# A change to a kernel

A Trainium2 kernel in Tile. Each change is traced through the code before it is run; then its result is given, and at the end why.

## The inputs

From the reference program:

~~~python
kernel_name = 'mk_perceiver_d1_seqx_r2_7116a6'
~~~

The reference program's inputs, by name, type and shape:

~~~text
x: float32 [1, 512, 512]
ctx_1024: float32 [1, 8192, 512]
L0_xattn_gamma_x: float32 [512]
L0_xattn_beta_x: float32 [512]
L0_xattn_gamma_l: float32 [512]
L0_xattn_beta_l: float32 [512]
L0_xattn_Wq: float32 [512, 512]
L0_xattn_Wkv: float32 [512, 1024]
L0_xattn_Wo: float32 [512, 512]
L0_attn_Wq: float32 [8, 512, 512]
L0_attn_bq: float32 [8, 512]
L0_attn_Wk: float32 [8, 512, 512]
L0_attn_bk: float32 [8, 512]
L0_attn_Wv: float32 [8, 512, 512]
L0_attn_bv: float32 [8, 512]
L0_attn_Wo: float32 [8, 512, 512]
L0_attn_bo: float32 [8, 512]
L0_attn_ln1_s: float32 [8, 512]
L0_attn_ln1_b: float32 [8, 512]
L0_attn_Wf1: float32 [8, 512, 2048]
L0_attn_bf1: float32 [8, 2048]
L0_attn_Wf2: float32 [8, 2048, 512]
L0_attn_bf2: float32 [8, 512]
L0_attn_ln2_s: float32 [8, 512]
L0_attn_ln2_b: float32 [8, 512]
L0_ffn_controller: float32 [512, 16, 4]
L0_ffn_f1: float32 [512, 16, 4, 64]
L0_ffn_f2: float32 [16, 4, 64, 512]
L0_ffn_bias: float32 [16, 4, 64]
~~~

## The kernel

This version passes the check below.

~~~python
from contextlib import ExitStack, nullcontext
import concourse.bass as bass
import concourse.tile as tile
from concourse import mybir
from concourse._compat import with_exitstack
from concourse.masks import make_identity
F32 = mybir.dt.float32
I32 = mybir.dt.int32
AF = mybir.ActivationFunctionType
ALU = mybir.AluOpType
AX = mybir.AxisListType
PSUM = bass.MemoryType.PSUM
DRAM = bass.MemoryType.DRAM
P = 128
D = 512
DC = D // P
T = 512
TT = T // P
CTX = 8192
BLK = 512
NBLK = CTX // BLK
SPT = 4
NT = NBLK // SPT
NCHUNK = (CTX + T) // P
HD = 64
NPAIR = 4
NL = 8
DFF = 2048
NF = DFF // P
GS = 16
NG = T // GS
NES = 64
SCALE = HD**-0.5
C_GX, C_BX, C_GL, C_BL = 0, 4, 8, 12
C_BQ, C_BK, C_BV = 16, 48, 80
C_BF1 = 112
C_EB = C_BF1 + NL * NF
C_S1, C_B1, C_S2, C_B2 = (C_EB + NES // 2 + i * NL * DC for i in range(4))
NCOL = C_B2 + NL * DC
R_BO, R_S1, R_B1, R_BF2, R_S2, R_B2 = range(6)
K_MASK, K_GM, K_TIE, K_PICK = 0, 512, 520, 536
NSQ = NES * (P // GS) // P
NC = K_PICK
NK = NC + NSQ * P
@with_exitstack
def perceiver_kernel(
    ctx: ExitStack, tc: tile.TileContext, x, cx, wq_x, wkv_x, wo_x, wq, wk, wv, wo, wf1, wf2,
    ctrl, f1, f2, cols, rows, consts, trig, out,
):
    nc = tc.nc
    def pool(name, bufs, space=None, stack=ctx, **kw):
        if space is not None:
            kw["space"] = space
        return stack.enter_context(tc.tile_pool(name=name, bufs=bufs, **kw))
    cpool = pool("const", 1)
    res = pool("res", 1)
    small = pool("small", 4)
    BIGW = DC * 512
    def big_tile(p, name):
        return p.tile([P, BIGW], F32, tag="big", name=name)
    ident = cpool.tile([P, P], F32, name="ident")
    make_identity(nc, ident)
    x_sb = res.tile([P, TT, D], F32, name="x_sb")
    col = cpool.tile([P, NCOL], F32, name="col")
    def stt(eng, out, a, c, b, op0, op1):
        if eng is nc.vector:
            return eng.scalar_tensor_tensor(out, a, c, b, op0, op1)
        eng.tensor_scalar(out, a, c, None, op0)
        return eng.tensor_tensor(out, out, b, op1)
    latest = [None]
    def rsqrt_of(var, n, eps, eng=nc.vector):
        ve = small.tile([P, n], F32, tag=f"ve{n}", name="ve")
        eng.tensor_scalar(ve, var, eps, None, ALU.add)
        vh = small.tile([P, n], F32, tag=f"vh{n}", name="vh")
        eng.tensor_scalar(vh, ve, -0.5, None, ALU.mult)
        yg = small.tile([P, n], I32, tag=f"yg{n}", name="yg")
        eng.tensor_scalar(yg, ve.bitcast(I32), -0.5, float(0x5F3759DF), ALU.mult, ALU.add)
        y = yg.bitcast(F32)
        for _ in range(3):
            t = small.tile([P, n], F32, tag=f"nt{n}", name="nt")
            if n == 1:
                stt(eng, t, y, y, vh, ALU.mult, ALU.mult)
            else:
                eng.tensor_tensor(t, y, y, ALU.mult)
                eng.tensor_tensor(t, t, vh, ALU.mult)
            y2 = small.tile([P, n], F32, tag=f"ny{n}", name="ny")
            latest[0] = stt(eng, y2, t, 1.5, y, ALU.add, ALU.mult)
            y = y2
        return y
    def moments(src, n):
        mv = small.tile([P, n, 2], F32, tag=f"mv{n}", name="mv")
        for i in range(n):
            st = small.tile([P, 6], F32, tag="st", name="st")
            nc.vector.bn_stats(st, src[:, i, :])
            nc.vector.bn_aggr(mv[:, i, :], st)
        return mv
    def normalize(dst, src, n, eps, roots=None):
        mv, r = roots or (moments(src, n), None)
        if r is None:
            r = rsqrt_of(mv[:, :, 1], n, eps)
        for i in range(n):
            last = nc.vector.tensor_scalar(
                dst[:, i, :], src[:, i, :], mv[:, i, 0:1], r[:, i : i + 1], ALU.subtract, ALU.mult
            )
        return last
    def weights(p, src, name, queue=nc.sync):
        w = big_tile(p, name)[:, : DC * 512].rearrange("p (c f) -> p c f", c=DC)
        queue.dma_start(out=w, in_=src.rearrange("(c p) f -> p c f", p=P))
        return w
    xa = ExitStack()
    wpool = pool("x_w", 1, stack=xa)
    tmp = pool("x_tmp", 1, stack=xa)
    xnp = pool("x_feat", 4, stack=xa)
    cbp = pool("x_rows", 4, stack=xa)
    xpool = pool("xattn", 1, stack=xa)
    kvp = pool("x_kv", 27, stack=xa)
    sp = pool("x_s", 18, stack=xa)
    ps_s = pool("ps_s", 5, PSUM, stack=xa)
    ps_m = pool("ps_m", 1, PSUM, stack=xa)
    ps_o = pool("ps_o", 1, PSUM, stack=xa)
    xa.enter_context(tc.manual_schedule(engines={nc.tensor.engine}))
    def rows_tile(name):
        return cbp.tile([P, D], F32, tag="rows", name=name)
    def kv_tile(name):
        return kvp.tile([P, BLK], F32, tag="kv", name=name)
    def bank(name, shape=None):
        return ps_s.tile(shape or [P, BLK], F32, tag="s", name=name)
    loaded = [None]
    def load_rows(tiles, src, engines=(nc.sync,)):
        for t, dst in enumerate(tiles):
            loaded[0] = engines[t % len(engines)].dma_start(out=dst, in_=src[t * P : (t + 1) * P, :])
    mvs, roots = {}, {}
    behind, copied, newest = [None, None], [None], [None, None]
    def queued(behind_of):
        return tc.issue_after(behind_of[0].ins) if behind_of[0] else nullcontext()
    def moments_of(b, t):
        if t == 0:
            mvs[b] = small.tile([P, TT, 2], F32, tag="mvx", name="mvx")
        st = small.tile([P, 6], F32, tag="st", name="st")
        with queued(behind):
            nc.vector.bn_stats(st, rows_of[b][t])
            nc.vector.bn_aggr(mvs[b][:, t, :], st)
    def roots_of(b):
        eng = nc.gpsimd if b > 2 else nc.vector
        with queued(behind):
            r = rsqrt_of(mvs[b][:, :, 1], TT, 1e-5, eng)
        n = small.tile([P, TT], F32, tag="nmr", name="nmr")
        stt(eng, n, mvs[b][:, :, 0], -1.0, r, ALU.mult, ALU.mult)
        roots[b] = r, n
    def centre(b, t):
        src = rows_of[b][t]
        r, n = roots[b]
        if b == 1 and t % 2:
            nc.vector.tensor_scalar(src, src, r[:, t : t + 1], n[:, t : t + 1], ALU.mult, ALU.add)
            return
        with queued(copied):
            nc.scalar.activation(src, src, AF.Identity, bias=n[:, t : t + 1], scale=r[:, t : t + 1])
    def normalizing(b):
        yield from ((1 + t // 2, moments_of, b, t) for t in range(TT))
        yield (3, roots_of, b)
        yield from ((6 + t // 2, centre, b, t) for t in range(TT))
    wkv = wpool.tile([P, 2, DC, D], F32, tag="wkv", name="wkv")
    ones = cpool.tile([P, HD], F32, name="ones")
    nc.gpsimd.memset(ones, 1.0)
    qT = xpool.tile([P, NPAIR, T], F32, tag="qT", name="qT")
    oT = [xpool.tile([P, 2, T], F32, tag=f"oT{p}", name=f"oT{p}") for p in range(2)]
    oT += [x_sb[:, 2 * i : 2 * i + 2, :] for i in range(2)]
    H2 = HD // 2
    k_sb, v_sb, xT, part, rows_of, trigs = {}, {}, {}, {}, {}, {}
    def transpose_rows(b, dc, gcol, bcol):
        tiles = rows_of[b]
        pt = bank("pt")
        for t in range(TT):
            nc.tensor.transpose(pt[:, t * P : (t + 1) * P], tiles[t][:, dc * P : (dc + 1) * P], ident)
        xT[b, dc] = xnp.tile([P, BLK], F32, tag="xn", name="xn")
        scale, shift = (col[:, c + dc : c + dc + 1] for c in (gcol, bcol))
        if b == 1 and dc % 2:
            nc.vector.tensor_scalar(xT[b, dc], pt, scale, shift, ALU.mult, ALU.add)
        else:
            nc.scalar.activation(xT[b, dc], pt, AF.Identity, bias=shift, scale=scale)
    def keys_of(b, j):
        pk = bank("pk")
        for dc in range(DC):
            nc.tensor.matmul(
                pk, wkv[:, 0, dc, j * P : (j + 1) * P], xT[b, dc], start=(dc == 0), stop=(dc == DC - 1)
            )
        half = j % 2
        if half == 0:
            for c in ("cos0", "sin0", "sin1", "cos1"):
                part[c] = tmp.tile([P, BLK], F32, tag=c, name=c)
        if b == 0:
            nc.scalar.copy(part["cos" + str(half)], pk)
        else:
            for i, c in enumerate(("cos", "sin")):
                nc.vector.tensor_tensor(part[c + str(half)], pk, trigs[b][:, i, :], ALU.mult)
        if half == 0:
            return
        lo, hi = part["cos0"], part["cos1"]
        if b:
            nc.gpsimd.tensor_tensor(lo, lo, part["sin1"], ALU.subtract)
            nc.gpsimd.tensor_tensor(hi, hi, part["sin0"], ALU.add)
        for p in (j - 1, j):
            k_sb[b, p] = kv_tile(f"k{b}_{p}")
            for h in range(2):
                src = slice((p % 2 * 2 + h) * H2, (p % 2 * 2 + h + 1) * H2)
                for i, half_of in enumerate((lo, hi)):
                    o = h * HD + i * H2
                    nc.sync.dma_start(out=k_sb[b, p][o : o + H2, :], in_=half_of[src, :])
    def values_of(b, t):
        pv = bank("pv")
        for dc in range(DC):
            nc.tensor.matmul(
                pv, xT[b, dc][:, t * P : (t + 1) * P], wkv[:, 1, dc, :], start=(dc == 0), stop=(dc == DC - 1)
            )
        for p in range(NPAIR):
            if t == 0:
                v_sb[b, p] = kv_tile(f"v{b}_{p}")
            nc.scalar.copy(v_sb[b, p][:, t * P : (t + 1) * P], pv[:, p * P : (p + 1) * P])
    wo_last, x_last = [], []
    def fetch_block(b):
        rows_of[b] = [rows_tile(f"cb{t}") for t in range(TT)]
        load_rows(
            rows_of[b], cx[(b - 1) * BLK : b * BLK, :], (nc.sync, nc.scalar) if b == 1 else (nc.sync,)
        )
        if b == 1:
            with tc.issue_after(loaded[0].ins):
                nc.scalar.dma_start(out=col, in_=cols)
            fetch_weights(0)
        trigs[b] = xpool.tile([P, 2, BLK], F32, tag="trig", name="tg", bufs=1)
        nc.sync.dma_start(out=trigs[b], in_=trig[:, b - 1])
    def normalize_block(b):
        for _, f, *a in normalizing(b):
            f(*a)
    def fetch_last():
        wo_last.extend(rows_tile(f"wo{p}") for p in range(NPAIR))
        load_rows(wo_last, wo_x)
    def fetch_weights(i):
        nc.sync.dma_start(out=wkv[:, i], in_=wkv_x[:, i * D : (i + 1) * D].rearrange("(c p) f -> p c f", p=P))
    fetch_block(1)
    rows_of[0] = [kv_tile(f"lat{t}") for t in range(TT)]
    load_rows(rows_of[0], x)
    fetch_weights(1)
    wqx = [kv_tile(f"wqx{c}") for c in range(DC)]
    load_rows(wqx, wq_x)
    normalize_block(1)
    for dc in range(DC):
        transpose_rows(1, dc, C_GX, C_BX)
    for j in range(DC):
        keys_of(1, j)
        if j == 1:
            for t in range(2):
                values_of(1, t)
    fetch_block(2)
    normalize_block(0)
    normalize_block(0)
    for t in range(2, TT):
        values_of(1, t)
    for dc in range(DC):
        transpose_rows(0, dc, C_GL, C_BL)
    for p in range(NPAIR):
        pk = bank("pq")
        for dc in range(DC):
            nc.tensor.matmul(
                pk, wqx[dc][:, p * P : (p + 1) * P], xT[0, dc], start=(dc == 0), stop=(dc == DC - 1)
            )
        nc.vector.tensor_scalar(qT[:, p, :], pk, SCALE, None, ALU.mult)
    for j in range(DC):
        keys_of(0, j)
        values_of(0, j)
    normalize_block(2)
    STEP = 3.25
    units, met, k = [], [0] * NPAIR, 0
    while min(met) < NCHUNK:
        p = k % NPAIR
        upto = min(NCHUNK, int(3 + STEP * k)) if k else 4
        if upto > met[p]:
            units.append((p, met[p], upto))
            met[p] = upto
        k += 1
    size = [c1 - c0 for p, c0, c1 in units]
    last_of = {p: max(u for u in range(len(units)) if units[u][0] == p) for p in range(NPAIR)}
    steps = [(u, i) for u, n in enumerate(size) for i in range(n)]
    end = [(sum(size[: u + 1]) - 1) // 2 for u in range(len(units))]
    todo = {}
    def at(s, f, *a):
        todo.setdefault(s, []).append((f, a))
    for b in range(2, NBLK + 1):
        begin, gap = 8 * (b - 2), 1 if b < NBLK else 2
        for dc in range(DC):
            if dc == 2 and b > 2:
                at(begin, values_of, b - 1, TT - 1)
            at(begin, transpose_rows, b, dc, C_GX, C_BX)
        at(begin, *((fetch_block, b + 1) if b < NBLK else (fetch_last,)))
        pieces = *((keys_of, j) for j in range(2)), (values_of, 0), *((keys_of, j) for j in (2, 3)), (values_of, 1), (values_of, 2)
        for j, (f, i) in enumerate(pieces, 1):
            at(begin + j * gap, f, b, i)
        for e, f, *a in normalizing(b + 1) if b < NBLK else ():
            at(begin + e, f, *a)
    at(begin + 8 * gap, values_of, NBLK, TT - 1)
    pieced = set(todo)
    scores, mx, mrow, alpha, mbc, es, po = {}, {}, {}, {}, {}, {}, {}
    def score(u, i):
        p, c0, c1 = units[u]
        b, o = divmod((c0 + i) * P, BLK)
        pc = [ps_s.tile([P, T], F32, tag="s", name="pc") for h in range(2)]
        for h in range(2):
            hs = slice(h * HD, (h + 1) * HD)
            nc.tensor.matmul(pc[h], k_sb[b, p][hs, o : o + P], qT[hs, p, :], start=True, stop=True)
        sc = scores[u, i] = sp.tile([P, 2, T], F32, tag="s", name="sc")
        for h in range(2):
            copied[0] = nc.scalar.copy(sc[:, h, :], pc[h])
            if i == 1:
                if h == 0:
                    mx[u] = xpool.tile([P, 2, T], F32, tag="mx", name="mx")
                behind[0] = nc.vector.tensor_tensor(mx[u][:, h, :], pc[h], scores[u, 0][:, h, :], ALU.max)
            elif i:
                behind[0] = nc.vector.tensor_tensor(mx[u][:, h, :], pc[h], mx[u][:, h, :], ALU.max)
    def maxima(u):
        p = units[u][0]
        new = small.tile([P, 2 * TT], F32, tag="mrow", name="mrow", bufs=8)
        for h in range(2):
            pt = bank("pmx", [P, TT, P])
            for qc in range(TT):
                nc.tensor.transpose(pt[:, qc, :], mx[u][:, h, qc * P : (qc + 1) * P], ident)
            hs = slice(h * TT, (h + 1) * TT)
            if p in mrow:
                nc.vector.tensor_reduce(pt[:, 0, :TT], pt, AX.X, ALU.max)
                newest[1] = nc.vector.tensor_tensor(new[:, hs], pt[:, 0, :TT], mrow[p][:, hs], ALU.max)
            else:
                nc.vector.tensor_reduce(new[:, hs], pt, AX.X, ALU.max)
        if p in mrow:
            a = alpha[u] = small.tile([P, 2 * TT], F32, tag="alpha", name="alpha", bufs=4)
            nc.gpsimd.tensor_tensor(a, mrow[p], new, ALU.subtract)
            nc.scalar.activation(a, a, AF.Exp)
        mrow[p] = new
    def maxima_rows(u):
        mbc[u] = ps_m.tile([P, 2, T], F32, tag="m", name="mbc")
        m = mrow[units[u][0]]
        for c in range(2 * TT):
            h, qc = divmod(c, TT)
            nc.tensor.transpose(
                mbc[u][:, h, qc * P : (qc + 1) * P], m[:, c : c + 1].to_broadcast([P, P]), ident
            )
    def shrink(u):
        p = units[u][0]
        pa = bank("pa")
        for qc in range(TT):
            for h in range(2):
                c = h * TT + qc
                nc.tensor.matmul(
                    pa[h * HD : (h + 1) * HD, qc * P : (qc + 1) * P],
                    alpha[u][:, c : c + 1].to_broadcast([P, HD]), ident,
                    start=True, stop=True,
                )
        nc.vector.tensor_tensor(
            oT[p], oT[p], pa.unsqueeze(1).to_broadcast([P, 2, T]), ALU.mult
        )
    def exponentials(u, i, late=False):
        sc = scores[u, i]
        with tc.issue_after((newest if late else behind)[1].ins):
            nc.vector.tensor_tensor(sc, sc, mbc[u], ALU.subtract)
        nc.scalar.activation(sc, sc, AF.Exp)
        if u in direct:
            return
        if i == 1:
            es[u] = (
                xpool.tile([P, 2, T], F32, tag="es", name="es") if u % 2 or units[u][2] < NCHUNK else
                xpool.tile([P, 2, BLK], F32, tag="trig", name="es", bufs=1)
            )
            nc.gpsimd.tensor_tensor(es[u], scores[u, 0], sc, ALU.add)
        elif i:
            nc.gpsimd.tensor_tensor(es[u], es[u], sc, ALU.add)
    def weigh(u, i):
        p, c0, c1 = units[u]
        b, t = divmod(c0 + i, TT)
        if i == 0:
            po[u] = bank("po") if u == len(size) - 2 else ps_o.tile([P, T], F32, tag="o", name="po")
            if u in direct:
                pds[u] = bank("pd")
        for h in range(2):
            nc.tensor.matmul(
                po[u][h * HD : (h + 1) * HD, :],
                v_sb[b, p][:, t * P + h * HD : t * P + (h + 1) * HD],
                scores[u, i][:, h, :], start=(i == 0), stop=(i == c1 - c0 - 1),
            )
        for h in range(2) if u in direct else ():
            nc.tensor.matmul(
                pds[u][h * HD : (h + 1) * HD, :], ones, scores[u, i][:, h, :],
                start=(i == 0), stop=(i == c1 - c0 - 1),
            )
        if i == c1 - c0 - 1:
            gather(oT[p][:, 0, :], po[u], u)
    outT, pds, recip, pcs = {}, {}, {}, []
    direct = {len(size) - 1}
    finals = sorted(range(NPAIR), key=lambda p: last_of[p])
    def project(ps, tiles):
        for t in tiles:
            if ps[0] == finals[0]:
                pcs.append(bank("pc") if t == TT - 1 else ps_s.tile([P, D], F32, tag="s", name="pc"))
            for p in ps:
                nc.tensor.matmul(
                    pcs[t], outT[p][:, t * P : (t + 1) * P], wo_last[p],
                    start=(p == finals[0]), stop=(p == finals[-1]),
                )
    def gather(dst, src, u):
        if u in alpha:
            nc.vector.tensor_tensor(dst, src, dst, ALU.add)
        else:
            nc.scalar.copy(dst, src)
    def sums(u):
        p = units[u][0]
        pd = pds[u] if u in direct else bank("pd")
        for h in range(2) if u not in direct else ():
            nc.tensor.matmul(pd[h * HD : (h + 1) * HD, :], ones, es[u][:, h, :], start=True, stop=True)
        gather(oT[p][:, 1, :], pd, u)
    def sums_by_query(u):
        p = units[u][0]
        pt = bank("psr", [P, TT, P])
        for qc in range(TT):
            nc.tensor.transpose(pt[:, qc, :], oT[p][:, 1, qc * P : (qc + 1) * P], ident)
        recip[p] = small.tile([P, TT, 2], F32, tag="recip", name="recip", bufs=2)
        nc.vector.reciprocal(recip[p], pt[:, :, 0:P:HD])
    def ones_over(u):
        p = units[u][0]
        pb = bank("pb")
        for qc in range(TT):
            for h in range(2):
                nc.tensor.matmul(
                    pb[h * HD : (h + 1) * HD, qc * P : (qc + 1) * P],
                    recip[p][:, qc, h : h + 1].to_broadcast([P, HD]), ident,
                    start=True, stop=True,
                )
        outT[p] = kv_tile(f"out{p}")
        nc.vector.tensor_tensor(outT[p], oT[p][:, 0, :], pb, ALU.mult)
    late_maxima, late_exponentials, late_weigh = (
        (lambda u: maxima(u)), (lambda u, i: exponentials(u, i, True)), (lambda u, i: weigh(u, i))
    )
    last = -1
    for u, n in enumerate(size):
        at(end[u], maxima if end[u] in pieced else late_maxima, u)
        at(end[u] + 1, maxima_rows, u)
        if units[u][1]:
            at(end[u] + 2, shrink, u)
        span = size[u + 1] if u + 1 < len(size) else n
        first = last + 1 if u + 2 < len(size) else 0
        for i in range(n):
            d = end[u] + 1 + i * span // n // 2
            at(d, late_exponentials if d in end[-3:] else exponentials, u, i)
            last = max(d + 1, first)
            at(last, late_weigh if u == len(size) - 2 and last == end[-1] else weigh, u, i)
        at(last, sums, u)
        if u == last_of[units[u][0]] and u + 1 < len(size):
            at(last + 1, sums_by_query, u)
            at(last + 2, ones_over, u)
    rank = {maxima_rows: 0, maxima: 2, exponentials: 3, shrink: 4, ones_over: 4, weigh: 5, sums: 6, late_weigh: 6.5, late_maxima: 7, late_exponentials: 8}
    for d in range(max(todo) + 1):
        behind[1] = behind[0]
        for s in steps[2 * d : 2 * d + 2]:
            score(*s)
        for f, a in sorted(todo.get(d, []), key=lambda e: rank.get(e[0], 1)):
            f(*a)
    x_last.extend(kv_tile(f"xl{t}") for t in range(TT))
    load_rows(x_last, x)
    sums_by_query(len(size) - 1)
    project(finals[:3], (0,))
    ones_over(len(size) - 1)
    rooted = {}
    for t in range(TT):
        project(finals[3:] if t == 0 else finals, (t,))
        with tc.issue_after(latest[0].ins) if t else nullcontext():
            nc.vector.tensor_tensor(x_sb[:, t, :], pcs[t], x_last[t], ALU.add)
        if t == 0:
            mv = moments(x_sb[:, :1], 1)
            rooted[0] = mv, rsqrt_of(mv[:, :, 1], 1, 1e-5)
    xa.close()
    big = pool("big", 2 * NT, reuse_waits="tile")
    def layer_weights(l):
        w = [weights(big, m[l], f"{n}{l}") for m, n in ((wk, "wk"), (wq, "wq"), (wv, "wv"), (wo, "wo"))]
        w.append([weights(big, wf1[l][:, i * 512 : (i + 1) * 512], f"w1_{l}_{i}") for i in range(4)])
        w.append([weights(big, wf2[l][i * 512 : (i + 1) * 512, :], f"w2_{l}_{i}") for i in range(4)])
        return w
    first = layer_weights(0)
    fc_ = pool("f_c", 1)
    w_c = fc_.tile([P, DC, NES], F32, name="w_c")
    nc.sync.dma_start(out=w_c, in_=ctrl.rearrange("(c p) e -> p c e", p=P))
    cst = fc_.tile([P, NC], F32, name="cst")
    nc.sync.dma_start(out=cst, in_=consts[:, :NC])
    pick = fc_.tile([NES, NSQ, P], F32, name="pick")
    nc.sync.dma_start(
        out=pick, in_=consts[:NES, K_PICK : K_PICK + NSQ * P].rearrange("s (q r) -> s q r", q=NSQ)
    )
    perm = fc_.tile([NES, T], F32, name="perm")
    def transpose_into(dst, src, t, space, tag):
        pt = space.tile([P, DC, P], F32, tag=tag, name="pt")
        for dc in range(DC):
            nc.tensor.transpose(pt[:, dc, :], src[:, dc * P : (dc + 1) * P], ident)
        nc.scalar.copy(dst[:, :, t * P : (t + 1) * P], pt)
    with ExitStack() as s_:
        mm = pool("ps_mm", 5, PSUM, stack=s_)
        acc = pool("ps_acc", 3, PSUM, stack=s_)
        cpl = pool("s_cur", 2, stack=s_)
        rpool = pool("s_rows", 1, stack=s_)
        gpool = pool("s_g", 4, stack=s_)
        hpool = pool("s_h", NF, stack=s_)
        e_ = ExitStack()
        qkv = pool("s_qkv", 2, stack=e_, side="right")
        fea = pool("s_fea", 4, stack=e_, side="right")
        H = T // 2
        EARLY = 5
        ncol = rpool.tile([P, C_BV - C_BQ], F32, name="ncol")
        nc.vector.tensor_scalar(ncol, col[:, C_BQ:C_BV], -1.0, None, ALU.mult)
        def elu1(ps, c, e, accum=None):
            n = ps.shape[-1]
            m = qkv.tile([P, n], F32, tag=f"m{n}", name="m")
            nc.scalar.activation(m, ps, AF.Relu, bias=ncol[:, c - C_BQ : c - C_BQ + 1], scale=-1.0)
            r = qkv.tile([P, n], F32, tag=f"r{n}", name="r")
            nc.scalar.activation(r, ps, AF.Relu, bias=col[:, c : c + 1])
            nc.scalar.activation(m, m, AF.Exp, scale=-1.0)
            nc.vector.scalar_tensor_tensor(m, m, -1.0, r, ALU.add, ALU.add)
            if accum is None:
                nc.vector.tensor_scalar(e, m, 1.0, None, ALU.add)
            else:
                nc.vector.tensor_scalar(e, m, 1.0, None, ALU.add, ALU.add, accum_out=accum)
        def feature(ps, w, c0, xT, t0=0, n=T):
            for dc in range(DC):
                nc.tensor.matmul(
                    ps[:, t0 : t0 + n], w[:, dc, c0 : c0 + P], xT[:, dc, t0 : t0 + n],
                    start=(dc == 0), stop=(dc == DC - 1),
                )
        def features(chunks, xT, turns, done):
            held = [(mm.tile([P, T], F32, tag="mm", name="ps"), *c) for c in chunks[:EARLY]]
            def tile_of(t, chunks_):
                for i in chunks_:
                    ps, w, c0 = held[i]
                    feature(ps, w, c0, xT, t * P, P)
                    if t % 2:
                        done(i, ps, (t - 1) * P, H)
            def half(t0, chunks_):
                for i in chunks_:
                    ps, w, c0 = held[i]
                    feature(ps, w, c0, xT, t0, H)
                    done(i, ps, t0, H)
            if 1 in turns:
                tile_of(0, (0, 1))
                turns[1]()
                tile_of(0, (2,))
                tile_of(1, (0, 1, 2))
            else:
                half(0, (0, 1, 2))
            half(0, (3,))
            turns[2]()
            half(0, (4,))
            turns[3]()
            tile_of(2, (0, 1))
            tile_of(3, (0, 1))
            half(H, (2, 3, 4))
            for i, (w, c0) in enumerate(chunks[EARLY:], EARLY):
                ps = mm.tile([P, T], F32, tag="mm", name="ps")
                feature(ps, w, c0, xT)
                done(i, ps, 0, T)
        def finish(ps, old, bias, t, eng):
            g = gpool.tile([P, D], F32, tag="g", name="g")
            nc.vector.tensor_tensor(g, ps, bias, ALU.add)
            nc.scalar.activation(g, g, AF.Gelu_apprx_tanh)
            nc.vector.tensor_tensor(g, g, old[:, t, :], ALU.add)
            mv = small.tile([P, 1, 2], F32, tag="mv1", name="mv")
            st = small.tile([P, 6], F32, tag="st", name="st")
            nc.vector.bn_stats(st, g)
            nc.vector.bn_aggr(mv[:, 0, :], st)
            r = rsqrt_of(mv[:, :, 1], 1, 1e-6)
            if eng is None:
                return g, mv[:, 0, 0:1], r
            if eng is nc.vector:
                last = nc.vector.tensor_scalar(g, g, mv[:, 0, 0:1], r, ALU.subtract, ALU.mult)
            else:
                n = small.tile([P, 1], F32, tag="nmr1", name="nmr")
                last = nc.vector.scalar_tensor_tensor(n, mv[:, 0, 0:1], -1.0, r, ALU.mult, ALU.mult)
                nc.scalar.activation(g, g, AF.Identity, bias=n, scale=r)
            return g, last
        def affine(dst, g, scale, shift):
            nc.vector.tensor_tensor(dst, g, scale, ALU.mult)
            nc.vector.tensor_tensor(dst, dst, shift, ALU.add)
        def turn(dst, g, t, c_scale, c_shift):
            pt = acc.tile([P, DC, P], F32, tag="acc", name="pt")
            for dc in range(DC):
                nc.tensor.transpose(pt[:, dc, :], g[:, dc * P : (dc + 1) * P], ident)
            for dc in range(DC):
                nc.scalar.activation(
                    dst[:, dc, t * P : (t + 1) * P], pt[:, dc, :], AF.Identity,
                    bias=col[:, c_shift + dc : c_shift + dc + 1], scale=col[:, c_scale + dc : c_scale + dc + 1],
                )
        def returned(t, chunks, pf=None):
            pf = acc.tile([P, D], F32, tag="acc", name="pf") if pf is None else pf
            for fc in chunks:
                nc.tensor.matmul(
                    pf, hT[fc][:, t * P : (t + 1) * P], w_2[fc // 4][:, fc % 4, :],
                    start=(fc == 0), stop=(fc == NF - 1),
                )
            return pf
        cur = cpl.tile([P, TT, D], F32, tag="cur", name="cur0")
        curT = cpl.tile([P, DC, T], F32, tag="curT", name="curT0")
        last = None
        for t in range(TT):
            with tc.issue_after(last.ins) if t else nullcontext():
                last = normalize(cur[:, t : t + 1], x_sb[:, t : t + 1], 1, 1e-5, rooted.get(t))
        s_.enter_context(tc.manual_schedule(engines={nc.tensor.engine}))
        transpose_into(curT, cur[:, 0, :], 0, acc, "acc")
        turns = {t: lambda dst=curT, src=cur[:, t, :], t=t: transpose_into(dst, src, t, acc, "acc") for t in (1, 2, 3)}
        for l in range(NL):
            w_k, w_q, w_v, w_o, w_1, w_2 = layer_weights(l) if l else first
            row = []
            for i in range(6):
                rt = rpool.tile([P, D], F32, tag="row", name=f"row{l}_{i}", bufs=9)
                nc.scalar.dma_start(out=rt, in_=rows[l, i].partition_broadcast(P))
                row.append(rt)
            kf, ksum, qf, y, vt = {}, {}, {}, {}, {}
            def taken(i, ps, t0, n):
                ac = i % DC
                ts = slice(t0, t0 + n)
                ps = ps[:, ts]
                if i < DC:
                    if t0 == 0:
                        kf[ac] = fea.tile([P, T], F32, tag="k", name="kf")
                        ksum[ac] = small.tile([P, 3], F32, tag="ksum", name="ksum", bufs=6)
                    k = ksum[ac]
                    elu1(ps, C_BK + l * DC + ac, kf[ac][:, ts], k[:, t0 // H : t0 // H + 1])
                    if t0:
                        nc.vector.tensor_tensor(k[:, 2:3], k[:, 0:1], k[:, 1:2], ALU.add)
                elif i < 2 * DC:
                    if t0 == 0:
                        qf[ac] = fea.tile([P, T], F32, tag="q", name="qf", bufs=2)
                    elu1(ps, C_BQ + l * DC + ac, qf[ac][:, ts])
                    if t0 + n == T:
                        y[ac] = fea.tile([P, T], F32, tag="y", name="y")
                        nc.vector.tensor_scalar(y[ac], qf[ac], ksum[ac][:, 2:3], 1e-6, ALU.mult, ALU.add)
                        nc.vector.reciprocal(y[ac], y[ac])
                        nc.gpsimd.tensor_tensor(y[ac], qf[ac], y[ac], ALU.mult)
                else:
                    c = C_BV + l * DC + ac
                    kvs = small.tile([P, 1], F32, tag="kvs", name="kvs")
                    nc.vector.scalar_tensor_tensor(
                        kf[ac], ps, col[:, c : c + 1], kf[ac], ALU.add, ALU.mult, accum_out=kvs
                    )
                    nc.vector.tensor_scalar(y[ac], y[ac], kvs, None, ALU.mult)
                    vt[ac] = y[ac]
            chunks = [(w, ac * P) for w in (w_k, w_q, w_v) for ac in range(DC)]
            features(chunks, curT, turns, taken)
            mid = cpl.tile([P, TT, D], F32, tag="cur", name="mid")
            midT = cpl.tile([P, DC, T], F32, tag="curT", name="midT")
            c1, c2 = (C_S1 + l * DC, C_B1 + l * DC), (C_S2 + l * DC, C_B2 + l * DC)
            gs = {}
            for t in range(TT):
                po = acc.tile([P, D], F32, tag="acc", name=f"po_{l}_{t}")
                for ac in range(DC):
                    if t == TT - 1 and ac == 2:
                        turn(midT, gs[0], 0, *c1)
                    nc.tensor.matmul(
                        po, vt[ac][:, t * P : (t + 1) * P], w_o[:, ac, :], start=(ac == 0), stop=(ac == DC - 1)
                    )
                gs[t], last = finish(po, cur, row[R_BO], t, nc.scalar)
            turns = {t: lambda dst=midT, g=gs[t], t=t, c=c1: turn(dst, g, t, *c) for t in (1, 2, 3)}
            hT = {}
            def hidden(fc, ps, t0, n):
                if t0 == 0:
                    hT[fc] = hpool.tile([P, T], F32, tag="h", name="h")
                ts = slice(t0, t0 + n)
                c = C_BF1 + l * NF + fc
                nc.scalar.activation(
                    hT[fc][:, ts], ps[:, ts], AF.Gelu_apprx_tanh, bias=col[:, c : c + 1]
                )
            features([(w_1[fc // 4], (fc % 4) * P) for fc in range(NF)], midT, turns, hidden)
            with tc.issue_after(last.ins):
                for t in range(TT):
                    affine(mid[:, t, :], gs[t], row[R_S1], row[R_B1])
            cur = cpl.tile([P, TT, D], F32, tag="cur", name="cur")
            if l + 1 == NL:
                break
            curT = cpl.tile([P, DC, T], F32, tag="curT", name="curT")
            for t in range(TT):
                pf = returned(t, range(NF))
                gs[t], last = finish(pf, mid, row[R_BF2], t, nc.vector)
                affine(cur[:, t, :], gs[t], row[R_S2], row[R_B2])
                if t and t < 3:
                    turn(curT, gs[t - 1], t - 1, *c2)
            turns = {t: lambda dst=curT, g=gs[t], t=t, c=c2: turn(dst, g, t, *c) for t in (2, 3)}
        e_.close()
        fs = pool("f_sel", 1, stack=s_, side="right")
        ft = pool("f_t", 2, stack=s_, side="right")
        w_f1 = [weights(big, f1[:, i * 512 : (i + 1) * 512], f"f1_{i}") for i in range(8)]
        z, zT = cur, cpl.tile([P, DC, T], F32, tag="curT", name="zT")
        selT = [fs.tile([P, NES, NG], F32, name=f"selT{dc}") for dc in range(DC)]
        GT = P // GS
        bds = {}
        def token_of(shape, name):
            return rpool.tile(shape, F32, tag="row", name=name, bufs=9)
        for t in range(TT):
            nc.gpsimd.tensor_tensor(x_sb[:, t, :], x_sb[:, t, :], row[R_B2], ALU.add)
        def renewed(t):
            g, mean, r = finish(pfs[t], mid, row[R_BF2], t, None)
            nc.vector.scalar_tensor_tensor(g, g, mean, row[R_S2], ALU.subtract, ALU.mult)
            nc.vector.scalar_tensor_tensor(x_sb[:, t, :], g, r, x_sb[:, t, :], ALU.mult, ALU.add)
            normalize(z[:, t : t + 1], x_sb[:, t : t + 1], 1, 1e-5)
        def turned(t):
            transpose_into(zT, z[:, t, :], t, mm, "mm")
        def chosen(t):
            ts = slice(t * P, (t + 1) * P)
            pl = mm.tile([NES, P], F32, tag="mm", name="pl")
            for dc in range(DC):
                nc.tensor.matmul(pl, w_c[:, dc, :], zT[:, dc, ts], start=(dc == 0), stop=(dc == DC - 1))
            lg = ft.tile([NES, GT, GS], F32, tag="lg", name="lg")
            nc.vector.tensor_tensor(
                lg, pl.rearrange("p (g s) -> p g s", s=GS),
                cst[:NES, K_TIE : K_TIE + GS].unsqueeze(1).to_broadcast([NES, GT, GS]), ALU.add,
            )
            gm = ft.tile([NES, GT], F32, name="gm")
            nc.vector.tensor_reduce(gm, lg, AX.X, ALU.max)
            nc.vector.tensor_tensor(
                perm[:, ts].rearrange("p (g s) -> p g s", s=GS), lg,
                gm.unsqueeze(2).to_broadcast([NES, GT, GS]), ALU.is_equal,
            )
        def spread(t):
            pp = mm.tile([P, NES], F32, tag="mm", name="pp")
            nc.tensor.transpose(pp, perm[:, t * P : (t + 1) * P], ident[:NES, :NES])
            bds[t] = token_of([P, NES, GT], "bd")
            nc.vector.tensor_tensor(
                bds[t], pp.unsqueeze(2).to_broadcast([P, NES, GT]),
                cst[:, K_GM : K_GM + GT].unsqueeze(1).to_broadcast([P, NES, GT]), ALU.mult,
            )
        def selected(t, dc):
            psl = mm.tile([P, NES, GT], F32, tag="mm", name="psl")
            nc.tensor.matmul(
                psl.rearrange("p e g -> p (e g)"), z[:, t, dc * P : (dc + 1) * P],
                bds[t].rearrange("p e g -> p (e g)"), start=True, stop=True,
            )
            eng = nc.vector.tensor_copy if (t, dc) in by_dve else nc.scalar.copy
            eng(selT[dc].rearrange("p e (g t) -> p e g t", t=TT)[:, :, :, t], psl)
        by_dve = (0, 0), (3, 0), (3, 2)
        px = []
        def taking(q):
            pe = mm.tile([P, T], F32, tag="mm", name="pe")
            nc.tensor.matmul(pe, pick[:, q, :], perm, start=True, stop=True)
            px.append(token_of([P, T], f"px{q}"))
            nc.vector.tensor_tensor(px[q], pe, cst[:, K_MASK : K_MASK + T], ALU.mult)
        pfs = {}
        between = {
            (2, 0): ((turned, 0),), (2, 1): ((chosen, 0),), (2, 2): ((spread, 0),),
            (3, 0): ((turned, 1),), (3, 1): ((chosen, 1),), (3, 2): ((spread, 1),),
        }
        for t in range(TT):
            for i in range(4):
                pfs[t] = returned(t, range(4 * i, 4 * i + 4), pfs.get(t))
                for f, *a in between.get((t, i), ()):
                    f(*a)
            renewed(t)
        w_f2 = []
        for o in range(4):
            w_f2.append([hpool.tile([P, D], F32, tag="h", name=f"f2_{o}_{k}") for k in range(4)])
            for k in range(4):
                nc.sync.dma_start(out=w_f2[o][k], in_=f2[o * 512 + k * P : o * 512 + (k + 1) * P, :])
        for o in (4, 5):
            w = cpl.tile([P, DC, D], F32, tag=("curT", "cur")[o % 2], name=f"f2_{o}")
            nc.sync.dma_start(out=w, in_=f2[o * 512 : (o + 1) * 512, :].rearrange("(c p) f -> p c f", p=P))
            w_f2.append([w[:, k, :] for k in range(4)])
        turned(2)
        selected(0, 0)
        chosen(2)
        for dc in range(1, DC):
            selected(0, dc)
        spread(2)
        for dc in range(DC):
            selected(1, dc)
        for dc in range(2):
            selected(2, dc)
        turned(3)
        selected(2, 2)
        chosen(3)
        selected(2, 3)
        spread(3)
        taking(0)
        for dc in range(DC):
            selected(3, dc)
        for q in range(1, NSQ):
            taking(q)
        inn = [token_of([P, 4 * (P // NG), NG], f"inn{i}") for i in range(2)]
        it2 = [
            cpl.tile([P, TT, D], F32, tag=("curT", "cur")[q % 2], name=f"it2_{q}") for q in range(NSQ)
        ]
        po = [
            (acc if t < 3 else mm).tile([P, D], F32, tag="acc" if t < 3 else "mm", name=f"po_f{t}")
            for t in range(TT)
        ]
        pics = {}
        def inner(o):
            pi = mm.tile([P, 2, HD], F32, tag="mm", name="pi")
            for e in range(2):
                for dc in range(DC):
                    for k in range(4):
                        c = 2 * k + e
                        nc.tensor.matmul(
                            pi[k * NG : (k + 1) * NG, e, :], selT[dc][:, 8 * o + c, :],
                            w_f1[o][:, dc, c * HD : (c + 1) * HD], start=(dc == 0), stop=(dc == DC - 1),
                        )
            pics[o] = ft.tile([P, 2, HD], F32, tag="lg", name="pic")
            nc.scalar.copy(pics[o], pi)
        def features_first(o):
            pt = mm.tile([P, 4, NG], F32, tag="mm", name="pti")
            nc.tensor.transpose(
                pt.rearrange("p k g -> p (k g)"), pics[o].rearrange("p e f -> p (e f)"), ident
            )
            i = inn[o // 4][:, 4 * (o % 4) : 4 * (o % 4) + 4, :]
            bcol = col[:, C_EB + 4 * o : C_EB + 4 * o + 4]
            nc.vector.tensor_tensor(i, pt, bcol.unsqueeze(2).to_broadcast([P, 4, NG]), ALU.add)
            nc.vector.tensor_scalar(i, i, 0.0, None, ALU.max)
        def outer(o):
            pis = [mm.tile([P, D], F32, tag="mm", name=f"pis{e}") for e in range(2)]
            for k in range(4):
                for e in range(2):
                    hs = slice(e * HD, (e + 1) * HD)
                    nc.tensor.matmul(
                        pis[e][k * NG : (k + 1) * NG, :], inn[o // 4][hs, 4 * (o % 4) + k, :], w_f2[o][k][hs, :],
                        start=True, stop=True,
                    )
            for e in range(2):
                it = token_of([P, D], "it") if e else gpool.tile([P, D], F32, tag="g", name="it")
                (nc.scalar.copy if e else nc.vector.tensor_copy)(it, pis[e])
                j = 2 * (o % 2) + e
                for t in range(TT):
                    (nc.sync if e else nc.gpsimd).dma_start(
                        out=it2[o // 2][j * NG : (j + 1) * NG, t, :],
                        in_=it.rearrange("(r t) d -> t r d", t=TT)[t],
                    )
        def returning(q):
            for t in range(TT):
                nc.tensor.matmul(
                    po[t], px[q][:, t * P : (t + 1) * P], it2[q][:, t, :], start=(q == 0), stop=(q == NSQ - 1)
                )
        NO = NES // 8
        for o in range(NO + 2):
            if o < NO:
                inner(o)
            if o < 2:
                w = weights(big, f2[(6 + o) * 512 : (7 + o) * 512, :], f"f2_{6 + o}", nc.scalar)
                w_f2.append([w[:, k, :] for k in range(4)])
            if 0 <= o - 1 < NO:
                features_first(o - 1)
            if o == 7:
                returning(0)
            if o >= 2:
                outer(o - 2)
        for q in range(1, NSQ):
            returning(q)
        for t in range(TT):
            y = gpool.tile([P, D], F32, tag="g", name="y")
            nc.vector.tensor_tensor(y, po[t], x_sb[:, t, :], ALU.add)
            (nc.scalar if t % 2 else nc.sync).dma_start(out=out[t * P : (t + 1) * P, :], in_=y)
def _constants():
    import numpy as np
    f = np.float32
    c = np.zeros((P, NK), f)
    rows = np.arange(P)
    c[:, K_MASK : K_MASK + T] = np.arange(T)[None, :] // GS % (P // GS) == rows[:, None] % (P // GS)
    c[:, K_GM : K_GM + P // GS] = np.arange(P // GS)[None, :] == rows[:, None] // GS
    c[:, K_TIE : K_TIE + GS] = np.linspace(0.0, 1e-6, GS).astype(f)
    j, k = rows // NG, rows % NG // (P // GS)
    for q in range(NSQ):
        c[8 * (2 * q + j // 2) + j % 2 + 2 * k, K_PICK + q * P + rows] = 1.0
    inv = (f(1.0) / np.power(f(10000.0), np.arange(0, HD, 2, dtype=f) / f(HD))).astype(f)
    theta = np.arange(CTX, dtype=f)[None, :] * inv[rows % (HD // 2)][:, None]
    trig = np.stack([np.cos(theta), np.sin(theta)], 1).astype(f)
    trig = trig.reshape(P, 2, NBLK, BLK).transpose(0, 2, 1, 3)
    return c, np.ascontiguousarray(trig)
def kernel(**inputs):
    import numpy as np
    import concourse.bacc as bacc
    from concourse.bass_utils import run_bass_kernel_spmd
    a = {k: np.asarray(v) for k, v in inputs.items()}
    xa, at, ff = ({k[len(s):]: v for k, v in a.items() if k.startswith(s)} for s in ("L0_xattn_", "L0_attn_", "L0_ffn_"))
    def by_feature(v):
        return v.reshape(-1, P).T
    cols = np.concatenate(
        [by_feature(v) for v in (
            xa["gamma_x"], xa["beta_x"], xa["gamma_l"], xa["beta_l"],
            at["bq"], at["bk"], at["bv"], at["bf1"], ff["bias"],
            at["ln1_s"], at["ln1_b"], at["ln2_s"], at["ln2_b"],
        )], axis=1,
    )
    rows = np.stack([at[k] for k in ("bo", "ln1_s", "ln1_b", "bf2", "ln2_s", "ln2_b")], axis=1)
    consts, trig = _constants()
    halves = np.arange(D).reshape(2, 4, 2, HD // 2).transpose(0, 2, 1, 3).reshape(D)
    halves = np.concatenate([halves, D + np.arange(D)])
    send = {
        "x": a["x"].reshape(T, D), "cx": a["ctx_1024"].reshape(CTX, D),
        "wq_x": xa["Wq"], "wkv_x": xa["Wkv"][:, halves], "wo_x": xa["Wo"],
        "wq": at["Wq"], "wk": at["Wk"], "wv": at["Wv"], "wo": at["Wo"], "wf1": at["Wf1"], "wf2": at["Wf2"],
        "ctrl": ff["controller"].reshape(D, NES), "f1": ff["f1"].reshape(D, NES * HD),
        "f2": ff["f2"].reshape(NES * HD, D),
        "cols": cols, "rows": rows, "consts": consts, "trig": trig,
    }
    nc = bacc.Bacc("TRN2", target_bir_lowering=False, num_devices=1)
    arrays, args = {}, []
    for name, v in send.items():
        v = np.ascontiguousarray(v)
        arrays[f"in_{name}"] = v
        args.append(
            nc.dram_tensor(f"in_{name}", v.shape, mybir.dt.from_np(v.dtype), kind="ExternalInput").ap()
        )
    out = nc.dram_tensor("out_0", (T, D), F32, kind="ExternalOutput")
    args.append(out.ap())
    with tile.TileContext(nc) as tc:
        perceiver_kernel(tc, *args)
    r = run_bass_kernel_spmd(nc, [arrays], core_ids=[0])
    return r.results[0]["out_0"].reshape(1, T, D)
~~~

## The check

Each version is built for the chip and then run in the instruction-level simulator with its race detector on. The run must end, and the outputs must be finite and agree with the reference within bounds. A version can fail by a data race, a semaphore race, a deadlock, NaN or inf, wrong values, a read of memory that it has not written, or a refusal by the build. The simulator fills memory that was never written with NaN and refuses most reads of bytes that still belong to an earlier tile. Tile gives a tile its slot at its first write; tiles of one tag take their slots in the order in which the code first writes them, while other ready work may be reordered; a deadlock over slots is found when the kernel is built.

## Change 1, to the kernel above

~~~diff
--- before.py
+++ after.py
@@ -558,6 +558,82 @@
                 ps = mm.tile([P, T], F32, tag="mm", name="ps")
                 feature(ps, w, c0, xT)
                 done(i, ps, 0, T)
+        class Seven:
+            def __init__(self, chunks, xT, sums_w, sums_x, tiles, out):
+                self.chunks, self.xT, self.tiles, self.out = chunks, xT, tiles, out
+                self.sw = sums_w.rearrange("p t d -> p (t d)").rearrange(
+                    "p (b s k m) -> p b s k m", b=2, s=4, k=2
+                )
+                self.sx = sums_x.rearrange("p c t -> p (c t)").rearrange("p (s k t) -> p s k t", s=4, k=2)
+                self.held, self.ps, self.o = {}, {}, {}
+            def a(self, p, i, j):
+                w, c0 = self.chunks[2 * p + i]
+                return w[:, 2 * j : 2 * j + 2, c0 : c0 + P]
+            def b(self, i, j, t0=0, n=H):
+                return self.xT[:, 2 * i : 2 * i + 2, j * H + t0 : j * H + t0 + n]
+            def weight_sums(self, p, which):
+                if 2 * p >= len(self.chunks):
+                    return
+                s1, s2, s3, s4 = (self.sw[:, p % 2, i] for i in range(4))
+                of = {
+                    1: (s1, self.a(p, 1, 0), self.a(p, 1, 1), ALU.add),
+                    2: (s2, s1, self.a(p, 0, 0), ALU.subtract),
+                    3: (s3, self.a(p, 0, 0), self.a(p, 1, 0), ALU.subtract),
+                    4: (s4, self.a(p, 0, 1), s2, ALU.subtract),
+                }
+                for i in which:
+                    nc.gpsimd.tensor_tensor(*of[i])
+            def token_sums(self, t):
+                t1, t2, t3, t4 = (self.sx[:, i, :, t * P : (t + 1) * P] for i in range(4))
+                b11, b12, b21, b22 = (self.b(i, j, t * P, P) for i in range(2) for j in range(2))
+                nc.vector.tensor_tensor(t1, b12, b11, ALU.subtract)
+                nc.vector.tensor_tensor(t2, b22, t1, ALU.subtract)
+                nc.gpsimd.tensor_tensor(t3, b22, b12, ALU.subtract)
+                return nc.vector.tensor_tensor(t4, b21, t2, ALU.subtract)
+            def product(self, ps, lhs, rhs):
+                for k in range(2):
+                    nc.tensor.matmul(ps, lhs[:, k], rhs[:, k], start=(k == 0), stop=(k == 1))
+            def bank(self, *halves):
+                b = acc.tile([P, 2, H], F32, tag="acc", name="pw")
+                for j, h in enumerate(halves):
+                    self.ps[h] = b[:, j, :]
+            def p12(self, p, t0=0, n=H):
+                if t0 == 0:
+                    self.held[p] = mm.tile([P, 2, H], F32, tag="mm", name="ps")
+                p1, p2 = (self.held[p][:, j, :] for j in range(2))
+                for j, ps in enumerate((p1, p2)):
+                    self.product(ps[:, t0 : t0 + n], self.a(p, 0, j), self.b(j, 0, t0, n))
+                if t0 + n == H:
+                    o0, o1 = self.o[p] = self.tiles(p)
+                    nc.scalar.copy(o1[:, :H], p1)
+                    nc.vector.tensor_tensor(o0[:, :H], o1[:, :H], p2, ALU.add)
+                    self.out(2 * p, o0[:, :H])
+            def p6(self, p, t0=0, n=H):
+                self.product(self.ps[p, 6][:, t0 : t0 + n], self.sw[:, p % 2, 1], self.sx[:, 1, :, t0 : t0 + n])
+                if t0 + n == H:
+                    o0, o1 = self.o[p]
+                    nc.vector.tensor_tensor(o0[:, H:], o1[:, :H], self.ps[p, 6], ALU.add)
+            def p7(self, p):
+                self.product(self.ps[p, 7], self.sw[:, p % 2, 2], self.sx[:, 2])
+                o0, o1 = self.o[p]
+                nc.vector.tensor_tensor(o1[:, :H], o0[:, H:], self.ps[p, 7], ALU.add)
+            def p5(self, p, t0=0, n=H):
+                self.product(self.ps[p, 5][:, t0 : t0 + n], self.sw[:, p % 2, 0], self.sx[:, 0, :, t0 : t0 + n])
+            def add5(self, p):
+                o0, o1 = self.o[p]
+                nc.vector.tensor_tensor(o1[:, H:], o1[:, :H], self.ps[p, 5], ALU.add)
+                nc.vector.tensor_tensor(o0[:, H:], o0[:, H:], self.ps[p, 5], ALU.add)
+            def p3(self, p):
+                self.product(self.ps[p, 3], self.sw[:, p % 2, 3], self.b(1, 1))
+                o = self.o[p][0][:, H:]
+                nc.vector.tensor_tensor(o, o, self.ps[p, 3], ALU.add)
+                self.out(2 * p, o)
+            def p4(self, p):
+                ps = self.held[p][:, 1, :]
+                self.product(ps, self.a(p, 1, 1), self.sx[:, 3])
+                o = self.o[p][1]
+                nc.vector.tensor_tensor(o[:, :H], o[:, :H], ps, ALU.add)
+                self.out(2 * p + 1, o)
         def finish(ps, old, bias, t, eng):
             g = gpool.tile([P, D], F32, tag="g", name="g")
             nc.vector.tensor_tensor(g, ps, bias, ALU.add)
@@ -660,15 +736,60 @@
                 gs[t], last = finish(po, cur, row[R_BO], t, nc.scalar)
             turns = {t: lambda dst=midT, g=gs[t], t=t, c=c1: turn(dst, g, t, *c) for t in (1, 2, 3)}
             hT = {}
-            def hidden(fc, ps, t0, n):
-                if t0 == 0:
+            def hidden(fc, h):
+                c = C_BF1 + l * NF + fc
+                nc.scalar.activation(h, h, AF.Gelu_apprx_tanh, bias=col[:, c : c + 1])
+            def hidden_tiles(p):
+                for fc in (2 * p, 2 * p + 1):
                     hT[fc] = hpool.tile([P, T], F32, tag="h", name="h")
-                ts = slice(t0, t0 + n)
-                c = C_BF1 + l * NF + fc
-                nc.scalar.activation(
-                    hT[fc][:, ts], ps[:, ts], AF.Gelu_apprx_tanh, bias=col[:, c : c + 1]
-                )
-            features([(w_1[fc // 4], (fc % 4) * P) for fc in range(NF)], midT, turns, hidden)
+                return hT[2 * p], hT[2 * p + 1]
+            s7 = Seven(
+                [(w_1[fc // 4], (fc % 4) * P) for fc in range(NF)], midT, cur, curT, hidden_tiles, hidden
+            )
+            for p in range(2):
+                s7.weight_sums(p, (1, 2, 3, 4))
+                s7.p12(p, 0, P)
+            turns[1]()
+            s7.p12(2, 0, P)
+            for p in range(3):
+                s7.p12(p, P, P)
+            s7.p12(3)
+            turns[2]()
+            s7.token_sums(0)
+            s7.p12(4)
+            turns[3]()
+            last = s7.token_sums(1)
+            for i in (5, 6):
+                s7.bank((0, i), (1, i))
+                for p in range(2):
+                    (s7.p5 if i == 5 else s7.p6)(p, 0, P)
+            for f in (s7.p5, s7.p6):
+                for p in range(2):
+                    f(p, P, P)
+            s7.bank((0, 7), (1, 7))
+            for p in range(2):
+                s7.p7(p)
+                s7.add5(p)
+                s7.weight_sums(p + 2, (1, 2, 3))
+            for p in range(2):
+                s7.p4(p)
+            s7.bank((0, 3), (1, 3))
+            for p in range(2):
+                s7.p3(p)
+                s7.weight_sums(p + 2, (4,))
+            for p in range(2, NF // 2):
+                if p > 2:
+                    s7.p12(p + 2) if p + 2 < NF // 2 else None
+                s7.bank((p, 6), (p, 7))
+                s7.p6(p)
+                s7.p7(p)
+                s7.bank((p, 5), (p, 3))
+                s7.p5(p)
+                s7.add5(p)
+                s7.weight_sums(p + 2, (1, 2, 3))
+                s7.p3(p)
+                s7.weight_sums(p + 2, (4,))
+                s7.p4(p)
             with tc.issue_after(last.ins):
                 for t in range(TT):
                     affine(mid[:, t, :], gs[t], row[R_S1], row[R_B1])
~~~

### Trace

**Step 1. Hunks.**
- Hunk 1 adds class `Seven`. It uses `cur` (tag "cur") and `curT` (tag "curT") as scratch for weight and token sums, `mm` banks (`held`), `acc` banks (`pw`), and Pool/Vector adds.
- Hunk 2 rewrites `hidden`, adds `hidden_tiles` (tag "h", 16 slots), and replaces the FFN-up `features(...)` with a Winograd schedule over 8 pairs. `last` becomes the second `token_sums` result. The `affine(mid...)` block stays behind `last`.

**Step 2. Names and shapes.** The defaults `n=H` are evaluated in the class body. `H = T // 2` is set earlier in the enclosing function, so it resolves.
- `cur` is [128,4,512]: 2048 = 2·4·2·128, so `sw` is [P,2,4,2,128].
- `curT` is [128,4,512]: 2048 = 4·2·256, so `sx` is [P,4,2,256].
- `a(p,i,j)` gives [P,2,128] and `b(i,j)` gives [P,2,n], both matching the sums.
- `lhs[:, k]` is [P,128]. For p=7, i=1, chunk 15 is `w_1[3]`, c0=384, ending at 512.

**Step 3. Algebra.** S1=A21+A22, S2=S1−A11, S3=A11−A21, S4=A12−S2. T1=B12−B11, T2=B22−T1, T3=B22−B12, and T4 is stored as B21−T2, the negative of the usual one. Following the outputs:
- `p12`: o1 left = P1, o0 left = P1+P2 = C11, then GELU.
- `p6`: o0 right = P1+P6 = U2. `p7`: o1 left = U2+P7 = U3.
- `add5`: o1 right = U3+P5 = C22, then o0 right = U2+P5.
- `p3`: o0 right += S4·B22, giving C12. `p4`: o1 left += A22·(B21−T2), giving C21.

Does any step read a value already overwritten? `add5` reads U3 in o1 left before `p4` changes it, and U2 before overwriting it. In the opening block, `p7(p)` then `add5(p)` precede `p4`. In the loop the order is p6, p7, p5, add5, p3, p4. GELU with each chunk's bias covers C11, C12 and both halves of o1 once each.

**Step 4. Is midT ready at each read?** `p12(p,0,P)` reads tokens 0–127 only, written by `turn(midT, gs[0], 0, *c1)`. `turns[1]()` precedes every `p12(p,P,P)` and `p12(3)`. `token_sums(0)` reads tokens 0–127 and 256–383 (tiles 0 and 2) after `turns[2]()`. `token_sums(1)` reads tiles 1 and 3 after `turns[3]()`. `p5(p,0,P)` reads only sums of t=0; `p7`, `p4` and `p3` run after both. The end test `t0 + n == H` is 128 on the first trip and 256 on the second, so `self.o[p]` exists before `p6`'s second slice.

**Step 5. Does scratch destroy live data?** `cur` is last wanted by `finish(po, cur, ...)` for t=0..3; `curT` by the QKV `features`. Both are traced before `Seven` writes them, so the tracked write-after-read dependencies order the new writes. The later residual uses `mid`. The new `cur` and `curT` get slots at first writes, in `affine(cur...)` and `turn(curT...)`, after the scratch readers. In layer 7, `z` and `zT` take their slots after `p3(7)`/`p4(7)`. `mid` takes the other "cur" slot, whose previous holder has been read out.

**Step 6. Sum buffers, parity p%2.** Pair 2 reuses pair 0's slots. `weight_sums(2,(1,2,3))` follows `p5(0)`, `p6(0)` and `p7(0)`; S4 is rewritten after `p3(0)`. The new S4 reads the new S2, made earlier. Middle trip p=4: sums for 6 come after p5/p6/p7 of 4, and S4 after p3(4). At p=6 and 7, `2 * p >= len(self.chunks)` returns at once. Pool's S2 reads S1 of the same partitions and carries a tracked dependency. All Pool operands are SBUF.

**Step 7. PSUM slots and PE order.** `held` 0..4 fill the five `mm` slots. QKV `ps` tiles are consumed earlier by `taken`. `p4(0)` and `p4(1)` reuse their own held banks and then free them. In the loop, p=2 adds none; p=3,4,5 add held 5,6,7, each finding a free slot. All pairs 0..7 are covered exactly once.

For `acc`, after the turns come banks 5, 6 and 7: three slots. The bank for 3 is the fourth and needs one of the three free: both `add5` calls were traced before it and need only products already issued. In the loop two banks are opened per trip, and the wait is always on earlier Vector reads. Can in-order PE wait on its own future? `add5(p)` needs `p7(p)` and `p5(p)`, both before the next opening. No cycle is found.

**Step 8. Bits and collisions.** One bank holds two groups, such as P1 and P2. A second `start` clears bits over the bank, and would break a group still open. `product` issues k=0 and k=1 back to back, so each group is complete first; the Trainium skill's PSUM page says only bits, not data, are cleared. `p7` writes the half beside `p6`'s while Vector may read P6: same bank. The accesses are within one tile, and Tile serializes same-bank pairs of different engines. `p3` beside `add5` and `p4` beside `p1`/`p2` reads have the same cover. Each bank is [P,2,256] fp32 = 2048 bytes.

**Step 9. Operand rules.** Every new Vector add has at most one PSUM input (`self.ps[...]`, `p2` or `ps`), with SBUF output starting at partition 0. Scalar reads `p1` and writes SBUF. No SBUF pool grows.

**Step 10. The h slots and weights.** Two tiles per pair, 16 per layer, equal to `NF`. `scalar.copy` writes o1 before o0 is written, which merely sets slot order. Next-layer tiles wait on the earlier `returned` matmuls. Both halves of each tile are written before `returned`. The `w_1` tiles now also have Pool readers; these are accessors on which release depends. The body of `reuse_waits="tile"` is not printed.

**Step 11. The `last` edge.** `affine(mid)` on Vector is put behind `token_sums(1)`, which depends on the turns and `gs`, not on `mid`'s values. The edge closes no loop. `last` is the handle returned by the T4 add, and has `.ins` like the others.

**Step 12. Rounding.** Winograd in fp32 adds a few rounding units in intermediates. Each layer normalizes. The `is_equal` selection could flip on a near tie; 64 × 32 maxima make that possible but unlikely, and a flip would touch one expert's group.

**Step 13. Weighing.** No certain fault was found. The riskiest access is the reuse of `curT`/`cur` as scratch while PE reads them; it is closed by all their former readers being traced earlier and by `s7` finishing before the new `cur` and `curT` are first written. Residual risk lies in rounding at the selection and in unprinted pool options. The forecast is a pass.

Verdict before the run: it passes the check (chance of passing: 86 in 100).

### Result

The version passed the check.

## Why change 1 passed

A near version deadlocked:

~~~text
DeadlockException: Deadlock detected!
Tile sw_8714 (needed by I-8716, InstTensorTensor from kernel.py::585) is waiting for a slot of tag 'big' of pool 'big' (bufs=8); all of that tag's slots are held by w1_0_0_8170, w1_0_1_8172, w1_0_2_8174, w1_0_3_8176, w2_0_0_8178, w2_0_1_8180, w2_0_2_8182, w2_0_3_8184.
Tile row1_4_9287 (needed by I-9288, InstDMACopy from kernel.py::690) is waiting for a slot of tag 'row' of pool 's_rows' (bufs=9); all of that tag's slots are held by row0_1_8304, row0_2_8306, row0_3_8308, row0_4_8310, row0_5_8312, row1_0_9279, row1_1_9281, row1_2_9283, row1_3_9285.
[cut]
~~~

From that version to this one:

~~~diff
--- before.py
+++ after.py
@@ -586,5 +586,5 @@
             def token_sums(self, t):
                 t1, t2, t3, t4 = (self.sx[:, i, :, t * P : (t + 1) * P] for i in range(4))
-                (b11, b12), (b21, b22) = ((self.b(i, j, t * P, P) for j in range(2)) for i in range(2))
+                b11, b12, b21, b22 = (self.b(i, j, t * P, P) for i in range(2) for j in range(2))
                 nc.vector.tensor_tensor(t1, b12, b11, ALU.subtract)
                 nc.vector.tensor_tensor(t2, b22, t1, ALU.subtract)
@@ -745,5 +745,5 @@
                 return hT[2 * p], hT[2 * p + 1]
             s7 = Seven(
-                [(w_1[fc // 4], (fc % 4) * P) for fc in range(NF)], midT, big_tile(big, "sw").rearrange("p (t d) -> p t d", t=TT), big_tile(big, "sx").rearrange("p (t d) -> p t d", t=DC), hidden_tiles, hidden
+                [(w_1[fc // 4], (fc % 4) * P) for fc in range(NF)], midT, cur, curT, hidden_tiles, hidden
             )
             for p in range(2):
~~~

The added sums need 2048 floats per partition each, while the FFN weights of the layer are resident. The "big" pool has 2 * NT = 8 slots, and one layer requests 12 tiles: four projections, four `w1` and four `w2`. The projections' slots are reused, leaving the eight slots with `w1` and `w2`.

The near version took `big_tile(big, "sw")` and `big_tile(big, "sx")`. Its message shows `sw_8714`, needed by I-8716, waiting while `w1_0_0` to `w1_0_3` and `w2_0_0` to `w2_0_3` hold every slot. The code shows why none frees: `w1` is still to be read by `weight_sums` and the products, and `w2` by `returned`, which needs `hT`. Those depend on `sw`. The wait on `row1_4` is likely a consequence, since layer 0's rows are not finished with.

This version passes `midT, cur, curT`, which already own slots. The old `cur` was last read by `finish(po, cur, row[R_BO], t, nc.scalar)` and `curT` by the query, key and value products. Tracked dependencies order the overwrites, and the replacements are first written after the last product. The rule comes from the message and the pool sizes in the code. The other changed line mends a second fault, which the deadlock hid: in the near version the inner generators were unpacked only after the outer one had run to `i` = 1, so `b11, b12` would have been the slices of `b21, b22` and the sums would have been wrong.

On a chip. No chip run of this version is shown, and a pass in the simulator leaves that open.

The trace in hindsight. The forecast was right. Step 5 decided it, with steps 6 and 7: the scratch is dead storage, parity slots are rewritten after their readers, and the PSUM slots cycle without a wait on later work. The trace did not count the "big" slots.

One step has a false detail. Step 11 says "the handle returned by the T4 add"; the line is `nc.vector.tensor_tensor(t4, b21, t2, ALU.subtract)`. The `.ins` conclusion stands.

The result settles step 12's doubt about near ties for the check's inputs, and the doubt in steps 10 and 13 about unprinted pool options for this build. Steps 10 and 13 leaned on those unprinted options.

To carry over. When a change adds scratch beside resident weights, count the tag's slots and ask whether each holder's last reader itself depends on the scratch. If dead tiles are reused instead, check that every former reader is traced before the first overwrite and that the replacement tiles are first written after the last scratch reader.
